# A change to a kernel

A Trainium2 kernel in raw Bass. Each change is traced through the code before it is run; then its result is given, and at the end why.

## The inputs

From the reference program:

~~~python
kernel_name = 'mk_lm_tower_d1_tok_ids768_r4_e644d3'
~~~

The reference program's inputs, by name, type and shape:

~~~text
x: int32 [8, 512]
L0_tok_weight: float32 [8000, 192]
L0_attn_ln1_w: float32 [192]
L0_attn_ln1_b: float32 [192]
L0_attn_ln2_w: float32 [192]
L0_attn_ln2_b: float32 [192]
L0_attn_decay: float32 [192]
L0_attn_first: float32 [192]
L0_attn_Wk_a: float32 [192, 192]
L0_attn_Wv_a: float32 [192, 192]
L0_attn_Wr_a: float32 [192, 192]
L0_attn_Wo_a: float32 [192, 192]
L0_attn_Wk_f: float32 [768, 192]
L0_attn_Wv_f: float32 [192, 768]
L0_attn_Wr_f: float32 [192, 192]
L0_ffn_in_weight: float32 [768, 192]
L0_ffn_in_bias: float32 [768]
L0_ffn_out_weight: float32 [768, 192]
~~~

## The kernel

This version passes the check below. Parts that the changes do not touch are left out, as marked.

~~~python
from contextlib import ExitStack
import concourse.bass as bass
from concourse import mybir
F32 = mybir.dt.float32
F32R = mybir.dt.float32r
I32 = mybir.dt.int32
U32 = mybir.dt.uint32
ALU = mybir.AluOpType
ACT = mybir.ActivationFunctionType
P = 128
EPS = 1e-5
M_START = -1e38
def tower(nc, x, table, ln1_w, ln1_b, ln2_w, ln2_b, decay, first, Wk, Wv, Wr, Wo, Wkf, Wvf, Wrf,
          w_in, b_in, w_out, out):
    B, T = x.shape
    VOCAB, C = table.shape
    HID = Wkf.shape[0]
    NT = T // P
    NH = HID // P
    CB = C - P
    PAIRS = B // 2
    assert T == 512 and P < C <= P + 64 and CB == 64 and HID % P == 0 and B % 2 == 0
    QKV = 5
    H0_SLOTS = 3
    steps = range(-2, PAIRS + 1)
    def has(p):
        return 0 <= p < PAIRS
    CHUNKS = {"qkv": QKV, "mix": NH + 2, "ffn": NH}
# ... lines 29 to 38 left out
    def chunk_end(kind, p, q):
        return chunks_to[norm_no[kind, p, q]]
    def chunk_start(kind, p, q):
        return chunk_end(kind, p, q) - CHUNKS[kind]
# ... lines 43 to 52 left out
    def tile_no(p, j):
        return 3 * p + (0, 2, 1)[j]
    with ExitStack() as ctx:
        def sb(name, shape, dt=F32):
            return ctx.enter_context(nc.sbuf_tensor(name, shape, dt))
        def sem(name):
            return ctx.enter_context(nc.semaphore(name))
# ... lines 60 to 69 left out
        kf_w = sb("kf_w", [P, 4, HID], F32R)
        in_w = sb("in_w", [P, 4, HID], F32R)
# ... lines 72 to 83 left out
        resid = sb("resid", [P, 2, NT, C])
        gate = sb("gate", [P, 2, NT, C])
        normed = sb("normed", [P, 2, NT, C])
        NE = len(norms)
# ... lines 88 to 124 left out
        ps_t = ctx.enter_context(nc.psum_tensor("ps_t", [P, 2, T], F32))
        ps_c = ctx.enter_context(nc.psum_tensor("ps_c", [P, 4, T], F32))
        ps_o = ctx.enter_context(nc.psum_tensor("ps_o", [P, 2, 512], F32))
        RING = 4
# ... lines 129 to 193 left out
        SPLIT_W = {id(qkv_w): nat_qkv_in, id(kf_w): nat_kf_in, id(in_w): nat_in_in}
        PREPS = len(prep) + 2
        def prep_bank(n):
            return ps_c[:, n + 1] if n < 3 else ps_o[:, (n - 3) % 2]
        def splits(k):
            return sum(item[0] in ("split", "rf") for item in prep[:k])
        block = ctx.enter_context(nc.Block())
        @block.sync
        def _(sp):
# ... lines 203 to 219 left out
            sp.dma_start(out_w[:], w_out.rearrange("(m p) c -> p m c", p=P)).then_inc(out_w_in, 16)
            for items, w, copied in ((8, rf_w, mix_halves_in), (8, kf_w, mix_halves_in),
                                     (len(prep), in_w, ffn_halves_in)):
                sp.wait_ge(prep_low, splits(items))
                sp.dma_start(w[0:64, 2:4, :].bitcast(F32), w[64:128, 2:4, :].bitcast(F32)).then_inc(copied, 16)
            for p in range(PAIRS):
                for q in range(2):
                    sp.wait_ge(o_freed, out_no["ffn", p, q] + 2)
                    sp.dma_start(out[2 * p + q].rearrange("(p j) c -> p (j c)", j=NT),
                                 resid[:, q].rearrange("p j c -> p (j c)")).then_inc(out_stored[q], 16)
            for q in range(2):
                sp.wait_ge(out_stored[q], 16 * PAIRS)
        @block.gpsimd
        def _(pool):
# ... lines 234 to 238 left out
            g.memset(minus_half[:], -0.5).then_inc(consts, 1)
            def clear_rows(p):
                if p >= H0_SLOTS:
                    pool.wait_ge(res_ready, 2 * (p - H0_SLOTS) + 2)
                g.memset(h0[:, p % H0_SLOTS], 0.0).then_inc(h0_cleared, 1)
            def gather(p, q):
                b = 2 * p + q
                pool.wait_ge(h0_cleared, p + 1)
                if b == 0:
                    pool.wait_ge(rows_ready, 1)
                for j in range(NT):
                    g.indirect_dma_start(
                        out=h0[:, p % H0_SLOTS, q, j, :], out_offset=None, in_=table,
                        in_offset=bass.IndirectOffsetOnAxis(ap=rows[:, b * NT + j:b * NT + j + 1], axis=0),
                        bounds_check=VOCAB - 1, oob_is_err=False).then_inc(gathered[b], 16)
            def inv_sqrt(kind, p, q):
                e = norm_no[kind, p, q]
                k = 2 if kind == "qkv" else 1
                if e == 0:
                    pool.wait_ge(consts, 2)
                pool.wait_ge(var_ready, e + 1)
                g.tensor_tensor(rstd[:, e, 0:k, :].rearrange("p k j -> p (k j)"),
                                var_arg[:, e, 0:k, :].rearrange("p k j -> p (k j)"),
                                minus_half[:, 0:k * NT], ALU.pow).then_inc(rstd_ready, 1)
            def first_residual(p, q):
                e = norm_no["qkv", p, q]
                pool.wait_ge(shift_ready, e + 1)
                if p:
                    pool.wait_ge(out_stored[q], 16 * p)
                for j in range(NT):
                    ins = g.tensor_scalar(resid[:, q, j, :], h0[:, p % H0_SLOTS, q, j, :],
                                          rstd[:, e, 0, j:j + 1], shift[:, e, 0, j:j + 1], ALU.mult, ALU.add)
                ins.then_inc(x0_ready, 1)
            def second_residual(p, q):
                pool.wait_ge(normed_ready, norm_no["mix", p, q] + 1)
                r = resid[:, q].rearrange("p j c -> p (j c)")
                g.tensor_tensor(r, r, h0[:, p % H0_SLOTS, q].rearrange("p j c -> p (j c)"),
                                ALU.add).then_inc(res_ready, 1)
            def weigh_values(p, j):
                t = tile_no(p, j)
                pool.wait_ge(e_ready, 2 * t + 2)
                if t:
                    pool.wait_ge(st_ready, 4 * t)
                pool.wait_ge(c_freed, taken_to("value", p, j))
                v = val[:, p % 2, j, :].unsqueeze(1).to_broadcast([P, 2, T])
                g.tensor_tensor(ev[:], ex[:, 2:4, :], v, ALU.mult).then_inc(ev_ready, 1)
            def weigh_centre(p, j):
                t = tile_no(p, j)
                pool.wait_ge(w_ready, 2 * t + 2)
                g.tensor_tensor(cen[:, 0, :], cen[:, 1, :], val[:, p % 2, j, :],
                                ALU.mult).then_inc(ecv_ready, 1)
            def weigh_states(p, j, *parts):
                t = tile_no(p, j)
                for n in parts or (0, 1):
                    pool.wait_ge(st_ready, 4 * t + 2 * n + 2)
                    s = st[:, 2 * n:2 * n + 2, :]
                    g.tensor_tensor(s, s, wt[:, t % 2], ALU.mult).then_inc(sw_ready, 1)
            def square(p, q):
                n = chunk_start("mix", p, q)
                for m in range(0, NH, 2):
                    pool.wait_ge(c_freed, n + m + 1)
                    h = hid[:, q, m, :]
                    g.tensor_tensor(h, h, h, ALU.mult).then_inc(even_ready, 1)
            clear_rows(0)
            gather(0, 0)
            gather(0, 1)
            inv_sqrt("qkv", 0, 0)
            inv_sqrt("qkv", 0, 1)
            clear_rows(1)
            gather(1, 0)
            gather(1, 1)
            weigh_values(0, 0)
            weigh_centre(0, 0)
            weigh_states(0, 0)
            inv_sqrt("qkv", 1, 0)
            weigh_values(0, 2)
            inv_sqrt("qkv", 1, 1)
            weigh_centre(0, 2)
            clear_rows(2)
            weigh_states(0, 2)
            first_residual(0, 0)
            gather(2, 0)
            weigh_values(0, 1)
            weigh_centre(0, 1)
            gather(2, 1)
            weigh_states(0, 1)
            inv_sqrt("qkv", 2, 0)
            inv_sqrt("qkv", 2, 1)
            inv_sqrt("mix", 0, 0)
            for s in range(1, PAIRS + 1):
                mix, wkv, nxt = s - 1, s, s + 2
                if has(mix):
                    first_residual(mix, 1)
                    second_residual(mix, 0)
                if has(wkv):
                    weigh_values(wkv, 0)
                if has(mix):
                    inv_sqrt("mix", mix, 1)
                if has(wkv):
                    weigh_centre(wkv, 0)
                    weigh_states(wkv, 0)
                if has(mix):
                    second_residual(mix, 1)
                if has(wkv):
                    weigh_values(wkv, 2)
                if has(mix):
                    square(mix, 0)
                if has(wkv):
                    weigh_centre(wkv, 2)
                    weigh_states(wkv, 2)
                if has(mix):
                    square(mix, 1)
                if has(wkv):
                    weigh_values(wkv, 1)
                if has(nxt) and nxt >= H0_SLOTS:
                    clear_rows(nxt)
                if has(mix):
                    inv_sqrt("ffn", mix, 0)
                if has(wkv):
                    weigh_centre(wkv, 1)
                    weigh_states(wkv, 1)
                if has(nxt) and nxt >= H0_SLOTS:
                    gather(nxt, 0)
                if has(mix):
                    inv_sqrt("ffn", mix, 1)
                if has(nxt):
                    if nxt >= H0_SLOTS:
                        gather(nxt, 1)
                    inv_sqrt("qkv", nxt, 0)
                    inv_sqrt("qkv", nxt, 1)
                if has(wkv):
                    first_residual(wkv, 0)
                    inv_sqrt("mix", wkv, 0)
        @block.scalar
        def _(act):
            a = nc.scalar
            own = [0]
            def after(ins):
                own[0] += 1
                ins.then_inc(act_step, 1)
                act.wait_ge(act_step, own[0])
            def prepare(first_item, last_item):
                for n, (kind, dst, nat, m, sizes, ln) in list(enumerate(prep))[first_item:last_item]:
# ... lines 382 to 386 left out
                    if kind == "split" or kind == "rf":
# ... lines 388 to 391 left out
                        at = m * P
                        sa = 1.0 if ln is None else vec_cols[:, 0, ln:ln + 1]
                        sb_ = 1.0 if ln is None else vec_cols[64:128, 1, ln:ln + 1]
                        a.activation(dst[:, 0, at:at + cols], bank[:, 0:cols], ACT.Identity, scale=sa)\
                            .then_inc(act_step, 1)
# ... lines 397 to 403 left out
                    elif kind == "wo":
# ... lines 405 to 410 left out
                        a.activation(wo_b[64:128, 1, :], bank[64:128, 256:256 + C], ACT.Identity, scale=0.5)\
                            .then_inc(prep_high, 1)
                    else:
                        a.activation(vf_w[:, m:m + 2, :], bank[:, 0:2 * C].rearrange("p (m c) -> p m c", c=C),
                                     ACT.Identity, scale=0.5).then_inc(prep_high, 1)
            def round_high(kind, p, q):
                e = norm_no[kind, p, q]
                act.wait_ge(t_filled, e + 1)
                if e >= 2:
                    act.wait_ge(c_filled, chunks_to[e - 2])
                a.activation(act_a[:, e % 2, 0, :], ps_t[:, 0], ACT.Identity).then_inc(high_ready, 1)
                a.activation(act_b[64:128, e % 2, :], ps_t[64:128, 1], ACT.Identity).then_inc(high_ready, 1)
# ... lines 423 to 446 left out
            def exp_steps(p, j):
                t, part = tile_no(p, j), j // 2
                act.wait_ge(d_ready, 2 * t + 1)
                a.activation(ex[:, 0:2, :], ex[:, 0:2, :], ACT.Exp, bias=wu[:, part, 0:1]).then_inc(e_ready, 1)
                act.wait_ge(d_ready, 2 * t + 2)
                a.activation(ex[:, 2:4, :], ex[:, 2:4, :], ACT.Exp).then_inc(e_ready, 1)
            def exp_weights(p, j):
                t, part = tile_no(p, j), j // 2
                act.wait_ge(w_arg, 2 * t + 1)
                a.activation(wt[:, t % 2], wt[:, t % 2], ACT.Exp).then_inc(w_ready, 1)
                act.wait_ge(w_arg, 2 * t + 2)
                a.activation(cen[:, 1, :], cen[:, 1, :], ACT.Exp, bias=wu[:, part, 1:2])\
                    .then_inc(w_ready, 1)
            def invert(p, j):
                t = tile_no(p, j)
                act.wait_ge(sum_ready, t + 1)
                d = wt[:, t % 2, 1, :]
                after(a.activation(d, d, ACT.Ln))
                a.activation(d, d, ACT.Exp, scale=-1.0).then_inc(rden_ready, 1)
            def take_mix(p, q):
                n = chunk_start("mix", p, q)
                if p:
                    act.wait_ge(o_filled, out_no["ffn", p - 1, q] + 2)
                for m in range(NH):
                    act.wait_ge(c_filled, n + m + 1)
                    a.activation(hid[:, q, m, :], ps_c[:, (n + m) % RING], ACT.Relu, bias=bias_kf[:, m:m + 1])\
                        .then_inc(c_freed, 1)
            def take_gate(p, q, h):
                n = chunk_start("mix", p, q)
                if p and h == 0:
                    act.wait_ge(h1_ready, 2 * p + q - 1)
                act.wait_ge(c_filled, n + NH + h + 1)
                a.activation(gate[:, q, 2 * h:2 * h + 2, :].rearrange("p j c -> p (j c)"),
                             ps_c[:, (n + NH + h) % RING, 0:2 * C], ACT.Tanh, scale=0.5).then_inc(c_freed, 1)
            def take_ffn(p, q):
                n = chunk_start("ffn", p, q)
                act.wait_ge(o_filled, out_no["chan", p, q] + 2)
                for m in range(NH):
                    act.wait_ge(c_filled, n + m + 1)
                    a.activation(hid[:, q, m, :], ps_c[:, (n + m) % RING], ACT.Gelu, bias=b_in_col[:, m:m + 1])\
                        .then_inc(c_freed, 1)
            prepare(0, 5)
            round_high("qkv", 0, 0)
            take_qkv(0, 0)
            round_high("qkv", 0, 1)
            exp_steps(0, 0)
            prepare(5, 7)
# ... lines 494 to 499 left out
            prepare(9, 12)
            round_high("qkv", 1, 0)
            take_qkv(1, 0)
            prepare(12, len(prep))
            round_high("qkv", 1, 1)
            exp_steps(0, 1)
            invert(0, 2)
            take_qkv(1, 1)
            exp_weights(0, 1)
            act.wait_ge(prep_filled, PREPS)
            bank = prep_bank(len(prep))
            a.activation(rf_bias[0:1, :], bank[0:1, 0:C], ACT.Identity).then_inc(act_step, 1)
            own[0] += 1
            a.activation(rf_bias_h[32:33, :].bitcast(F32R), bank[32:33, 0:C], ACT.Identity)\
                .then_inc(prep_high, 1)
            invert(0, 1)
            round_high("qkv", 2, 0)
            for s in range(1, PAIRS + 1):
                mix, wkv, prj, nxt = s - 1, s, s + 1, s + 2
                if has(prj):
                    round_high("qkv", prj, 1)
                    take_qkv(prj, 0)
                if has(wkv):
                    exp_steps(wkv, 0)
                if has(mix):
                    round_high("mix", mix, 0)
                if has(prj):
                    take_qkv(prj, 1)
                if has(wkv):
                    exp_weights(wkv, 0)
                if has(mix) and has(prj):
                    round_high("mix", mix, 1)
                if has(mix):
                    take_mix(mix, 0)
                if has(wkv):
                    exp_steps(wkv, 2)
                if has(mix):
                    take_gate(mix, 0, 0)
                    take_gate(mix, 0, 1)
                if has(mix) and not has(prj):
                    round_high("mix", mix, 1)
                if has(wkv):
                    invert(wkv, 0)
                    exp_weights(wkv, 2)
                if has(mix):
                    take_mix(mix, 1)
                if has(wkv):
                    exp_steps(wkv, 1)
                if has(mix):
                    take_gate(mix, 1, 0)
                    take_gate(mix, 1, 1)
                if has(wkv):
                    invert(wkv, 2)
                    exp_weights(wkv, 1)
                if has(mix):
                    round_high("ffn", mix, 0)
                    take_ffn(mix, 0)
                if has(wkv):
                    invert(wkv, 1)
                if has(mix):
                    round_high("ffn", mix, 1)
                    take_ffn(mix, 1)
                if has(nxt):
                    round_high("qkv", nxt, 0)
        @block.vector
        def _(dve):
            v = nc.vector
            own = [0]
            def step(ins):
                own[0] += 1
                ins.then_inc(dve_step, 1)
                return own[0]
            def after(ins):
                dve.wait_ge(dve_step, step(ins))
            def set_up():
                dve.wait_ge(ids_in, 16)
                after(v.tensor_scalar(id_ok[:], ids[:], 0.0, None, ALU.is_ge))
# ... lines 577 to 602 left out
            def prepare(first_item, last_item):
                for n, (kind, dst, nat, m, sizes, ln) in list(enumerate(prep))[first_item:last_item]:
                    bank = prep_bank(n)
                    if kind not in ("split", "rf"):
                        continue
                    dve.wait_ge(prep_high, n + 1)
                    cols, at = sum(sizes), m * P
                    sa = 1.0 if ln is None else vec_cols[:, 0, ln:ln + 1]
                    sb_ = 1.0 if ln is None else vec_cols[64:128, 1, ln:ln + 1]
                    step(v.scalar_tensor_tensor(dst[:, 1, at:at + cols], bank[:, 0:cols], sa,
                                                dst[:, 0, at:at + cols].bitcast(F32), ALU.mult, ALU.subtract))
                    for half in (1, 0) if n < 3 else (0,):
                        rows_out = slice(0, 64) if half else slice(64, 128)
                        ins = v.scalar_tensor_tensor(dst[rows_out, 3, at:at + cols],
                                                     bank[64:128, 256:256 + cols], sb_,
                                                     dst[64:128, 2, at:at + cols].bitcast(F32),
                                                     ALU.mult, ALU.subtract)
                        if half:
                            step(ins)
                    ins.then_inc(prep_low, 1)
            def statistics(kind, p, q, src):
# ... lines 624 to 633 left out
                v.tensor_scalar(var_arg[:, e, 0, :], var, EPS, None, ALU.add).then_inc(var_ready, 1)
            def normalise(kind, p, q, src):
                e = norm_no[kind, p, q]
                k = 2 if kind == "qkv" else 1
                dve.wait_ge(rstd_ready, e + 1)
                mean = mean_var[:, e, :, 0].unsqueeze(1).to_broadcast([P, k, NT])
                v.scalar_tensor_tensor(shift[:, e, 0:k, :], mean, -1.0, rstd[:, e, 0:k, :],
                                       ALU.mult, ALU.mult).then_inc(shift_ready, 1)
                dve.wait_ge(shift_ready, e + 1)
                if e >= 2:
                    dve.wait_ge(t_filled, e - 1)
                for j in range(NT):
                    ins = v.tensor_scalar(normed[:, e % 2, j, :], src[:, j, :], rstd[:, e, k - 1, j:j + 1],
                                          shift[:, e, k - 1, j:j + 1], ALU.mult, ALU.add)
                    if j < NT - 1:
                        step(ins)
                ins.then_inc(normed_ready, 1)
            def embed_statistics(p, q):
                dve.wait_ge(gathered[2 * p + q], 16 * NT)
                statistics("qkv", p, q, h0[:, p % H0_SLOTS, q])
            def embed_normalise(p, q):
                normalise("qkv", p, q, h0[:, p % H0_SLOTS, q])
            def split_low(kind, p, q):
                e = norm_no[kind, p, q]
                dve.wait_ge(high_ready, 2 * e + 1)
                v.tensor_tensor(act_a[:, e % 2, 1, :], ps_t[:, 0], act_a[:, e % 2, 0, :].bitcast(F32),
                                ALU.subtract).then_inc(low_ready, 1)
                dve.wait_ge(high_ready, 2 * e + 2)
                v.tensor_tensor(act_b[0:64, e % 2, :], ps_t[64:128, 1], act_b[64:128, e % 2, :].bitcast(F32),
                                ALU.subtract).then_inc(low_ready, 1)
# ... lines 664 to 666 left out
            def maxima(p, j):
                t, part, k = tile_no(p, j), j // 2, key[:, p % 2, j, :]
                w = wu[:, part, 0:1].to_broadcast([P, T])
                dve.wait_ge(c_freed, taken_to("key", p, j))
                if t:
                    dve.wait_ge(w_arg, 2 * t - 1)
                step(v.tensor_tensor_scan(mx[:, 1:T + 1], w, k, M_START, ALU.add, ALU.max))
                done = step(v.tensor_tensor_scan(bass.AP(mx, 2 * T, [[2 * (T + 1), P], [-1, T]]),
                                                 w, bass.AP(key, ((p % 2) * 3 + j) * T + T - 1, [[6 * T, P], [-1, T]]),
                                                 M_START, ALU.add, ALU.max))
                dve.wait_ge(dve_step, done)
                v.tensor_tensor(ex[:, 0:2, :], mx_excl, mx_incl, ALU.subtract).then_inc(d_ready, 1)
                v.tensor_tensor(ex[:, 2:4, :], k.unsqueeze(1).to_broadcast([P, 2, T]), mx_incl, ALU.subtract)\
                    .then_inc(d_ready, 1)
            def common_max(p, j):
                t, part, k = tile_no(p, j), j // 2, key[:, p % 2, j, :]
                m = cen[:, 0, :]
                if t:
                    dve.wait_ge(sum_ready, t)
                if t >= 2:
                    dve.wait_ge(z_ready, t - 1)
                after(v.tensor_tensor(m, mx[:, 0:T], mx_b[:, 1:T + 1], ALU.max))
                after(v.scalar_tensor_tensor(m, k, wu[:, part, 1:2], m, ALU.add, ALU.max))
                v.tensor_tensor(wt[:, t % 2], mx_excl, m.unsqueeze(1).to_broadcast([P, 2, T]), ALU.subtract)\
                    .then_inc(w_arg, 1)
                v.tensor_tensor(cen[:, 1, :], k, m, ALU.subtract).then_inc(w_arg, 1)
            def back(tile, offset, count):
                return bass.AP(tile[:].tensor, offset, [[tile[:].ap[0][0], P], [-1, count]])
            def scans(p, j):
                t = tile_no(p, j)
                for n, (data, base) in enumerate(((ev, 0), (ex, 2 * T))):
                    if n == 0:
                        dve.wait_ge(ev_ready, t + 1)
                    src = ev[:, 0, :] if n == 0 else ex[:, 2, :]
                    v.tensor_tensor_scan(st[:, 2 * n, 1:T], ex[:, 0, 0:T - 1], src[:, 0:T - 1], 0.0,
                                         ALU.mult, ALU.add).then_inc(st_ready, 1)
                    v.tensor_tensor_scan(back(st, (2 * n + 1) * T + T - 2, T - 1),
                                         back(ex, T + T - 1, T - 1), back(data, base + T + T - 1, T - 1), 0.0,
                                         ALU.mult, ALU.add).then_inc(st_ready, 1)
            def sums(p, j):
                t = tile_no(p, j)
                dve.wait_ge(sw_ready, 2 * t + 2)
                dve.wait_ge(ecv_ready, t + 1)
                s = st[:].rearrange("p (n d) t -> p n d t", d=2)
                after(v.tensor_tensor(wt[:, t % 2], s[:, :, 0, :], s[:, :, 1, :], ALU.add))
                v.tensor_tensor(wt[:, t % 2], wt[:, t % 2], cen[:], ALU.add).then_inc(sum_ready, 1)
            def gated(p, j):
                t = tile_no(p, j)
                dve.wait_ge(rden_ready, t + 1)
                dve.wait_ge(c_freed, taken_to("receptance", p, j))
                y, r = wt[:, t % 2, 0, :], rec[:, p % 2, j, :]
                after(v.tensor_tensor(y, y, wt[:, t % 2, 1, :], ALU.mult))
                if p:
                    dve.wait_ge(o_filled, out_no["attn", p - 1, min(j, 1)] + 2)
                v.scalar_tensor_tensor(mixed[:, j, :], r, 1.0, y, ALU.add, ALU.mult).then_inc(z_ready, 1)
            def add_attention(p, q):
                n = out_no["attn", p, q]
                dve.wait_ge(x0_ready, 2 * p + q + 1)
                for h in range(2):
                    dve.wait_ge(o_filled, n + h + 1)
                    r = resid[:, q, 2 * h:2 * h + 2, :].rearrange("p j c -> p (j c)")
                    v.tensor_tensor(r, ps_o[:, h, 0:2 * C], r, ALU.add).then_inc(o_freed, 1)
                dve.wait_ge(o_freed, n + 2)
                statistics("mix", p, q, resid[:, q])
            def square(p, q):
                n = chunk_start("mix", p, q)
                for m in range(1, NH, 2):
                    dve.wait_ge(c_freed, n + m + 1)
                    h = hid[:, q, m, :]
                    v.tensor_tensor(h, h, h, ALU.mult).then_inc(odd_ready, 1)
            def add_channel_mix(p, q):
                n = out_no["chan", p, q]
                dve.wait_ge(c_freed, chunk_end("mix", p, q))
                for h in range(2):
                    dve.wait_ge(o_filled, n + h + 1)
                    g = gate[:, q, 2 * h:2 * h + 2, :].rearrange("p j c -> p (j c)")
                    v.scalar_tensor_tensor(g, g, 1.0, ps_o[:, h, 0:2 * C], ALU.add, ALU.mult).then_inc(o_freed, 1)
                dve.wait_ge(o_freed, n + 2)
                dve.wait_ge(res_ready, 2 * p + q + 1)
                r = resid[:, q].rearrange("p j c -> p (j c)")
                v.tensor_tensor(r, r, gate[:, q].rearrange("p j c -> p (j c)"), ALU.add).then_inc(h1_ready, 1)
                dve.wait_ge(h1_ready, 2 * p + q + 1)
                statistics("ffn", p, q, resid[:, q])
            def add_ffn(p, q):
                n = out_no["ffn", p, q]
                for h in range(2):
                    dve.wait_ge(o_filled, n + h + 1)
                    r = resid[:, q, 2 * h:2 * h + 2, :].rearrange("p j c -> p (j c)")
                    v.tensor_tensor(r, ps_o[:, h, 0:2 * C], r, ALU.add).then_inc(o_freed, 1)
            def fold_channel_biases():
                dve.wait_ge(nat_kf_in, 16)
                for m in range(NH):
                    fold_bias(bias_kf, nat_kf, ln2b_all, m)
                step(v.tensor_copy(ln2b_rep[:, 0, :], vec_cols[:, 0, 4:5].to_broadcast([P, P])))
                step(v.memset(ln2b_rep[0:64, 1, :], 0.0))
                v.tensor_copy(ln2b_rep[64:128, 1, :], vec_cols[64:128, 1, 4:5].to_broadcast([64, P]))\
                    .then_inc(bias_ready, 1)
            set_up()
            set_edges()
            embed_statistics(0, 0)
            prepare(0, 1)
            embed_normalise(0, 0)
            prepare(1, 3)
            embed_statistics(0, 1)
            split_low("qkv", 0, 0)
            dve.wait_ge(lnb_in, 32)
            dve.wait_ge(nat_qkv_in, 16 * 7)
            for m in range(QKV):
                fold_bias(bias_qkv, nat_qkv, ln1b_all, m)
            v.tensor_scalar(bias_half[:], bias_qkv[:], 0.5, None, ALU.mult).then_inc(bias_ready, 1)
            embed_normalise(0, 1)
            prepare(3, 5)
            maxima(0, 0)
            split_low("qkv", 0, 1)
            common_max(0, 0)
            scans(0, 0)
            prepare(5, 7)
            embed_statistics(1, 0)
            maxima(0, 2)
            sums(0, 0)
            embed_statistics(1, 1)
            common_max(0, 2)
            embed_normalise(1, 0)
            prepare(7, 9)
            scans(0, 2)
            gated(0, 0)
            split_low("qkv", 1, 0)
            embed_normalise(1, 1)
            maxima(0, 1)
            prepare(9, len(prep))
            sums(0, 2)
            fold_channel_biases()
            split_low("qkv", 1, 1)
            common_max(0, 1)
            gated(0, 2)
            scans(0, 1)
            dve.wait_ge(prep_high, len(prep) + 1)
            v.tensor_tensor(rf_bias[32:33, :], prep_bank(len(prep))[32:33, 0:C],
                            rf_bias_h[32:33, :], ALU.subtract).then_inc(prep_low, 1)
            embed_statistics(2, 0)
            embed_statistics(2, 1)
            add_attention(0, 0)
            embed_normalise(2, 0)
            embed_normalise(2, 1)
            sums(0, 1)
            gated(0, 1)
            split_low("qkv", 2, 0)
            for s in range(1, PAIRS + 1):
                mix, wkv, prj, nxt = s - 1, s, s + 1, s + 2
                if has(prj):
                    split_low("qkv", prj, 1)
                if has(mix):
                    normalise("mix", mix, 0, resid[:, 0])
                if has(wkv):
                    maxima(wkv, 0)
                if has(mix):
                    add_attention(mix, 1)
                if has(wkv):
                    common_max(wkv, 0)
                if has(mix):
                    split_low("mix", mix, 0)
                    normalise("mix", mix, 1, resid[:, 1])
                if has(wkv):
                    scans(wkv, 0)
                    maxima(wkv, 2)
                if has(mix):
                    split_low("mix", mix, 1)
                if has(wkv):
                    sums(wkv, 0)
                    common_max(wkv, 2)
                    scans(wkv, 2)
                    gated(wkv, 0)
                if has(mix):
                    square(mix, 0)
                if has(wkv):
                    maxima(wkv, 1)
                    sums(wkv, 2)
                    common_max(wkv, 1)
                if has(mix):
                    square(mix, 1)
                    add_channel_mix(mix, 0)
                if has(wkv):
                    scans(wkv, 1)
                if has(mix):
                    normalise("ffn", mix, 0, resid[:, 0])
                if has(wkv):
                    gated(wkv, 2)
                if has(mix):
                    split_low("ffn", mix, 0)
                    add_channel_mix(mix, 1)
                if has(wkv):
                    sums(wkv, 1)
                if has(mix):
                    normalise("ffn", mix, 1, resid[:, 1])
                if has(nxt):
                    embed_statistics(nxt, 0)
                    embed_statistics(nxt, 1)
                if has(mix):
                    split_low("ffn", mix, 1)
                if has(nxt):
                    embed_normalise(nxt, 0)
                    embed_normalise(nxt, 1)
                if has(wkv):
                    gated(wkv, 1)
                if has(mix):
                    add_ffn(mix, 0)
                if has(wkv):
                    add_attention(wkv, 0)
                if has(nxt):
                    split_low("qkv", nxt, 0)
                if has(mix):
                    add_ffn(mix, 1)
        @block.tensor
        def _(pe):
            mm = nc.tensor.matmul
            def turn(dst, src, rows_in):
                return nc.tensor.transpose(dst, src, ident[0:rows_in, 0:rows_in])
            def prepare(first_item, last_item):
                for n, (kind, dst, nat, m, sizes, ln) in list(enumerate(prep))[first_item:last_item]:
                    bank = prep_bank(n)
                    if kind == "split":
                        sem_in = SPLIT_W[id(dst)]
                        pe.wait_ge(sem_in, 16 * 7 if sem_in is nat_qkv_in else 16)
                    else:
                        pe.wait_ge({"wo": nat_wo_in, "rf": nat_rf_in, "vf": nat_vf_in}[kind], 32)
                    if n >= 5:
                        pe.wait_ge(prep_high, n - 1)
                        pe.wait_ge(prep_low, splits(n - 1))
                    at = 0
                    if kind == "vf":
                        for i in range(2):
                            c = slice((m + i) * P, (m + i + 1) * P)
                            turn(bank[:, i * C:i * C + P], nat[:, 0, c], P)
                            ins = turn(bank[:, i * C + P:i * C + C], nat[0:CB, 1, c], CB)
                    else:
                        for i, size in enumerate(sizes):
                            turn(bank[:, at:at + size], nat[0:size, m + i, 0:P], size)
# ... lines 904 to 906 left out
            def transposes(kind, p, q):
                e = norm_no[kind, p, q]
                pe.wait_ge(normed_ready, e + 1)
                if e:
                    pe.wait_ge(low_ready, 2 * e)
                for j in range(NT):
                    cols = slice(j, T, NT) if kind == "qkv" else slice(j * P, (j + 1) * P)
                    turn(ps_t[:, 0, cols], normed[:, e % 2, j, 0:P], P)
                    ins = turn(ps_t[:, 1, cols], normed[:, e % 2, j, C - P:C], P)
                ins.then_inc(t_filled, 1)
            def project(kind, p, q, w, chunks):
                e = norm_no[kind, p, q]
                n = chunk_start(kind, p, q)
                pe.wait_ge(low_ready, 2 * e + 2)
                high, low, b = act_a[:, e % 2, 0, :], act_a[:, e % 2, 1, :], act_b[:, e % 2, :]
                for m in range(chunks):
                    if n + m >= RING:
                        pe.wait_ge(c_freed, n + m + 1 - RING)
                    o, c = ps_c[:, (n + m) % RING], slice(m * P, (m + 1) * P)
                    mm(o, w[:, 0, c], high, start=True, stop=False)
                    mm(o, w[:, 1, c], high, start=False, stop=False)
                    mm(o, w[:, 0, c], low, start=False, stop=False)
                    mm(o, w[:, 2, c], b, start=False, stop=False)
                    mm(o, w[:, 3, c], b, start=False, stop=True).then_inc(c_filled, 1)
            def gate_rows(p, q, halves=(0, 1)):
                e = norm_no["mix", p, q]
                n = chunk_start("mix", p, q) + NH
                for h in halves:
                    pe.wait_ge(c_freed, n + h + 1 - RING)
                    for i in range(2):
                        tok = slice((2 * h + i) * P, (2 * h + i + 1) * P)
                        o = ps_c[:, (n + h) % RING, i * C:(i + 1) * C]
                        high, low, b = act_a[:, e % 2, 0, tok], act_a[:, e % 2, 1, tok], act_b[:, e % 2, tok]
                        mm(o, high, rf_w[:, 0, :], start=True, stop=False)
                        mm(o, high, rf_w[:, 1, :], start=False, stop=False)
                        mm(o, low, rf_w[:, 0, :], start=False, stop=False)
                        mm(o, b, rf_w[:, 2, :], start=False, stop=False)
                        mm(o, b, rf_w[:, 3, :], start=False, stop=False)
                        ins = mm(o, rf_pick[:], rf_bias[:], start=False, stop=True)
                    ins.then_inc(c_filled, 1)
            def attention_out(p, q):
                n = out_no["attn", p, q]
                pe.wait_ge(z_ready, tile_no(p, 1 if q else 2) + 1)
                for h in range(2):
                    if n + h >= 2:
                        pe.wait_ge(o_freed, n + h - 1)
                    for i in range(2):
                        o, tok = ps_o[:, h, i * C:(i + 1) * C], slice(2 * h + i, T, NT)
                        mm(o, mixed[:, q, tok], wo_a[:], start=True, stop=False)
                        ins = mm(o, mixed[:, 2, tok], wo_b[:, q, :], start=False, stop=True)
                    ins.then_inc(o_filled, 1)
            def hidden_out(kind, p, q, w, tiles, chunk_ready):
                n = out_no[kind, p, q]
                for j in tiles:
# ... lines 961 to 969 left out
                    if i == 1:
                        ins.then_inc(o_filled, 1)
            def channel_out(p, q, tiles=range(NT)):
                hidden_out("chan", p, q, vf_w, tiles, lambda m: (odd_ready if m % 2 else even_ready,
                                                                 (2 * p + q) * NH // 2 + m // 2 + 1))
            def ffn_out(p, q):
                hidden_out("ffn", p, q, out_w, range(NT),
                           lambda m: (c_freed, chunk_start("ffn", p, q) + m + 1))
            pe.wait_ge(consts, 1)
            pe.wait_ge(vecs_in, 16 * 6)
# ... lines 980 to 983 left out
            pe.wait_ge(prep_low, splits(3))
            project("qkv", 0, 0, qkv_w, QKV)
            transposes("qkv", 0, 1)
            prepare(5, 7)
            project("qkv", 0, 1, qkv_w, QKV)
            prepare(7, 12)
            transposes("qkv", 1, 0)
            project("qkv", 1, 0, qkv_w, QKV)
            prepare(12, len(prep))
            transposes("qkv", 1, 1)
            project("qkv", 1, 1, qkv_w, QKV)
            pe.wait_ge(bias_ready, 2)
            pe.wait_ge(prep_high, len(prep))
            pe.wait_ge(prep_low, splits(len(prep) - 1))
            o = prep_bank(len(prep))[:, 0:C]
            mm(o, ln2b_rep[:, 0, :], nat_rf_t[:, 0, :], start=True, stop=False)
            mm(o, ln2b_rep[:, 1, :], nat_rf_t[:, 1, :], start=False, stop=True).then_inc(prep_filled, 1)
            pe.wait_ge(prep_low, splits(len(prep)) + 1)
            pe.wait_ge(out_w_in, 16)
            attention_out(0, 0)
            transposes("qkv", 2, 0)
            for s in range(1, PAIRS + 1):
                mix, wkv, prj, nxt = s - 1, s, s + 1, s + 2
                if has(prj):
                    transposes("qkv", prj, 1)
                if has(prj) and has(mix):
                    attention_out(mix, 1)
                if has(prj):
                    project("qkv", prj, 0, qkv_w, QKV)
                if has(mix):
                    transposes("mix", mix, 0)
                if has(mix) and not has(prj):
                    attention_out(mix, 1)
                if has(prj):
                    project("qkv", prj, 1, qkv_w, QKV)
                if has(mix) and has(prj):
                    transposes("mix", mix, 1)
                if mix == 0:
                    pe.wait_ge(mix_halves_in, 16 * 2)
                if has(mix):
                    project("mix", mix, 0, kf_w, NH)
                    gate_rows(mix, 0)
                if has(mix) and not has(prj):
                    transposes("mix", mix, 1)
                if has(mix):
                    project("mix", mix, 1, kf_w, NH)
                    channel_out(mix, 0)
                    gate_rows(mix, 1)
                    channel_out(mix, 1, range(NT - 1))
                    transposes("ffn", mix, 0)
                    channel_out(mix, 1, [NT - 1])
                if mix == 0:
                    pe.wait_ge(ffn_halves_in, 16)
                if has(mix):
                    project("ffn", mix, 0, in_w, NH)
                    transposes("ffn", mix, 1)
                    ffn_out(mix, 0)
                    project("ffn", mix, 1, in_w, NH)
                if has(wkv):
                    attention_out(wkv, 0)
                if has(nxt):
                    transposes("qkv", nxt, 0)
                if has(mix):
                    ffn_out(mix, 1)
_INS = ["x", "L0_tok_weight", "L0_attn_ln1_w", "L0_attn_ln1_b", "L0_attn_ln2_w", "L0_attn_ln2_b",
        "L0_attn_decay", "L0_attn_first", "L0_attn_Wk_a", "L0_attn_Wv_a", "L0_attn_Wr_a", "L0_attn_Wo_a",
        "L0_attn_Wk_f", "L0_attn_Wv_f", "L0_attn_Wr_f", "L0_ffn_in_weight", "L0_ffn_in_bias",
        "L0_ffn_out_weight"]
def kernel(**inputs):
    import numpy as _np
    import concourse.bacc as _bacc
    from concourse import mybir as _mybir
    from concourse.bass_utils import run_bass_kernel_spmd as _run
    nc = _bacc.Bacc("TRN2", target_bir_lowering=False, num_devices=1)
    arrays, args = {}, []
    for name in _INS:
        a = _np.ascontiguousarray(inputs[name])
        arrays[f"in_{name}"] = a
        args.append(nc.dram_tensor(f"in_{name}", a.shape, _mybir.dt.from_np(a.dtype), kind="ExternalInput").ap())
    shape = tuple(inputs["x"].shape) + (inputs["L0_tok_weight"].shape[1],)
    out = nc.dram_tensor("out", shape, _mybir.dt.float32, kind="ExternalOutput").ap()
# ... lines 1065 to 1068 left out
~~~

## The check

Each version is built for the chip and then run in the instruction-level simulator with its race detector on. The run must end, and the outputs must be finite and agree with the reference within bounds. A version can fail by a data race, a semaphore race, a deadlock, NaN or inf, wrong values, a read of memory that it has not written, or a refusal by the build. The simulator fills memory that was never written with NaN and refuses most reads of bytes that still belong to an earlier tile. The race detector takes semaphore waits and drains, with what follows from them, as order. Queue order serves between TensorE's matmuls and transposes, except in the row-tile case below; on another engine it does not order a compute instruction's write after an earlier compute instruction's read, whatever the distance. It also counts as data races, when nothing orders them, two engines on one PSUM bank and 32-partition quadrant, reads included; two matmuls from different row tiles of one tiling mode into one bank and quadrant; and two Pool instructions in which different Q7 cores both read or both write the same 16 partitions, the cores being counted from each operand's start partition. A wait on an engine's compute instruction covers its earlier compute instructions. Most reads of SBUF or PSUM bytes last written under another tensor's name are refused, padding included.

## Change 1, to the kernel above

~~~diff
--- before.py
+++ after.py
@@ -305,6 +305,7 @@
             inv_sqrt("qkv", 0, 0)
             inv_sqrt("qkv", 0, 1)
             clear_rows(1)
+            clear_rows(2)
             gather(1, 0)
             gather(1, 1)
             weigh_values(0, 0)
@@ -313,54 +314,46 @@
             inv_sqrt("qkv", 1, 0)
             weigh_values(0, 2)
             inv_sqrt("qkv", 1, 1)
+            gather(2, 0)
             weigh_centre(0, 2)
-            clear_rows(2)
             weigh_states(0, 2)
+            gather(2, 1)
             first_residual(0, 0)
-            gather(2, 0)
             weigh_values(0, 1)
             weigh_centre(0, 1)
-            gather(2, 1)
-            weigh_states(0, 1)
             inv_sqrt("qkv", 2, 0)
             inv_sqrt("qkv", 2, 1)
+            weigh_states(0, 1)
             inv_sqrt("mix", 0, 0)
             for s in range(1, PAIRS + 1):
                 mix, wkv, nxt = s - 1, s, s + 2
-                if has(mix):
-                    first_residual(mix, 1)
-                    second_residual(mix, 0)
+                first_residual(mix, 1)
+                second_residual(mix, 0)
                 if has(wkv):
                     weigh_values(wkv, 0)
-                if has(mix):
-                    inv_sqrt("mix", mix, 1)
+                inv_sqrt("mix", mix, 1)
                 if has(wkv):
                     weigh_centre(wkv, 0)
                     weigh_states(wkv, 0)
-                if has(mix):
-                    second_residual(mix, 1)
+                second_residual(mix, 1)
                 if has(wkv):
                     weigh_values(wkv, 2)
-                if has(mix):
-                    square(mix, 0)
+                square(mix, 0)
                 if has(wkv):
                     weigh_centre(wkv, 2)
                     weigh_states(wkv, 2)
-                if has(mix):
-                    square(mix, 1)
+                square(mix, 1)
                 if has(wkv):
                     weigh_values(wkv, 1)
                 if has(nxt) and nxt >= H0_SLOTS:
                     clear_rows(nxt)
-                if has(mix):
-                    inv_sqrt("ffn", mix, 0)
+                inv_sqrt("ffn", mix, 0)
                 if has(wkv):
                     weigh_centre(wkv, 1)
                     weigh_states(wkv, 1)
                 if has(nxt) and nxt >= H0_SLOTS:
                     gather(nxt, 0)
-                if has(mix):
-                    inv_sqrt("ffn", mix, 1)
+                inv_sqrt("ffn", mix, 1)
                 if has(nxt):
                     if nxt >= H0_SLOTS:
                         gather(nxt, 1)
@@ -463,11 +456,11 @@
                 d = wt[:, t % 2, 1, :]
                 after(a.activation(d, d, ACT.Ln))
                 a.activation(d, d, ACT.Exp, scale=-1.0).then_inc(rden_ready, 1)
-            def take_mix(p, q):
+            def take_mix(p, q, chunks=range(NH)):
                 n = chunk_start("mix", p, q)
-                if p:
+                if p and 0 in chunks:
                     act.wait_ge(o_filled, out_no["ffn", p - 1, q] + 2)
-                for m in range(NH):
+                for m in chunks:
                     act.wait_ge(c_filled, n + m + 1)
                     a.activation(hid[:, q, m, :], ps_c[:, (n + m) % RING], ACT.Relu, bias=bias_kf[:, m:m + 1])\
                         .then_inc(c_freed, 1)
@@ -512,53 +505,50 @@
             own[0] += 1
             a.activation(rf_bias_h[32:33, :].bitcast(F32R), bank[32:33, 0:C], ACT.Identity)\
                 .then_inc(prep_high, 1)
+            round_high("qkv", 2, 0)
             invert(0, 1)
-            round_high("qkv", 2, 0)
             for s in range(1, PAIRS + 1):
                 mix, wkv, prj, nxt = s - 1, s, s + 1, s + 2
                 if has(prj):
                     round_high("qkv", prj, 1)
                     take_qkv(prj, 0)
+                else:
+                    round_high("mix", mix, 0)
                 if has(wkv):
                     exp_steps(wkv, 0)
-                if has(mix):
+                if has(prj):
                     round_high("mix", mix, 0)
                 if has(prj):
                     take_qkv(prj, 1)
                 if has(wkv):
                     exp_weights(wkv, 0)
-                if has(mix) and has(prj):
+                if has(prj):
                     round_high("mix", mix, 1)
-                if has(mix):
-                    take_mix(mix, 0)
+                take_mix(mix, 0)
                 if has(wkv):
                     exp_steps(wkv, 2)
-                if has(mix):
-                    take_gate(mix, 0, 0)
-                    take_gate(mix, 0, 1)
-                if has(mix) and not has(prj):
+                if not has(prj):
                     round_high("mix", mix, 1)
+                take_gate(mix, 0, 0)
+                take_gate(mix, 0, 1)
+                take_mix(mix, 1, range(2))
                 if has(wkv):
                     invert(wkv, 0)
                     exp_weights(wkv, 2)
-                if has(mix):
-                    take_mix(mix, 1)
+                take_mix(mix, 1, range(2, NH))
                 if has(wkv):
                     exp_steps(wkv, 1)
-                if has(mix):
-                    take_gate(mix, 1, 0)
-                    take_gate(mix, 1, 1)
+                take_gate(mix, 1, 0)
+                take_gate(mix, 1, 1)
                 if has(wkv):
                     invert(wkv, 2)
                     exp_weights(wkv, 1)
-                if has(mix):
-                    round_high("ffn", mix, 0)
-                    take_ffn(mix, 0)
+                round_high("ffn", mix, 0)
+                take_ffn(mix, 0)
                 if has(wkv):
                     invert(wkv, 1)
-                if has(mix):
-                    round_high("ffn", mix, 1)
-                    take_ffn(mix, 1)
+                round_high("ffn", mix, 1)
+                take_ffn(mix, 1)
                 if has(nxt):
                     round_high("qkv", nxt, 0)
         @block.vector
@@ -793,89 +783,80 @@
             split_low("qkv", 1, 0)
             embed_normalise(1, 1)
             maxima(0, 1)
+            sums(0, 2)
             prepare(9, len(prep))
-            sums(0, 2)
+            split_low("qkv", 1, 1)
             fold_channel_biases()
-            split_low("qkv", 1, 1)
             common_max(0, 1)
             gated(0, 2)
             scans(0, 1)
+            embed_statistics(2, 0)
             dve.wait_ge(prep_high, len(prep) + 1)
             v.tensor_tensor(rf_bias[32:33, :], prep_bank(len(prep))[32:33, 0:C],
                             rf_bias_h[32:33, :], ALU.subtract).then_inc(prep_low, 1)
-            embed_statistics(2, 0)
             embed_statistics(2, 1)
+            embed_normalise(2, 0)
             add_attention(0, 0)
-            embed_normalise(2, 0)
             embed_normalise(2, 1)
+            split_low("qkv", 2, 0)
             sums(0, 1)
             gated(0, 1)
-            split_low("qkv", 2, 0)
             for s in range(1, PAIRS + 1):
                 mix, wkv, prj, nxt = s - 1, s, s + 1, s + 2
                 if has(prj):
                     split_low("qkv", prj, 1)
-                if has(mix):
-                    normalise("mix", mix, 0, resid[:, 0])
+                normalise("mix", mix, 0, resid[:, 0])
+                if not has(prj):
+                    split_low("mix", mix, 0)
                 if has(wkv):
                     maxima(wkv, 0)
-                if has(mix):
-                    add_attention(mix, 1)
+                add_attention(mix, 1)
                 if has(wkv):
                     common_max(wkv, 0)
-                if has(mix):
+                if has(prj):
                     split_low("mix", mix, 0)
-                    normalise("mix", mix, 1, resid[:, 1])
+                normalise("mix", mix, 1, resid[:, 1])
                 if has(wkv):
                     scans(wkv, 0)
                     maxima(wkv, 2)
-                if has(mix):
-                    split_low("mix", mix, 1)
+                split_low("mix", mix, 1)
                 if has(wkv):
                     sums(wkv, 0)
                     common_max(wkv, 2)
                     scans(wkv, 2)
                     gated(wkv, 0)
-                if has(mix):
-                    square(mix, 0)
+                square(mix, 0)
                 if has(wkv):
                     maxima(wkv, 1)
                     sums(wkv, 2)
                     common_max(wkv, 1)
-                if has(mix):
-                    square(mix, 1)
-                    add_channel_mix(mix, 0)
+                square(mix, 1)
+                add_channel_mix(mix, 0)
                 if has(wkv):
                     scans(wkv, 1)
-                if has(mix):
-                    normalise("ffn", mix, 0, resid[:, 0])
+                normalise("ffn", mix, 0, resid[:, 0])
                 if has(wkv):
                     gated(wkv, 2)
-                if has(mix):
-                    split_low("ffn", mix, 0)
-                    add_channel_mix(mix, 1)
+                split_low("ffn", mix, 0)
+                add_channel_mix(mix, 1)
                 if has(wkv):
                     sums(wkv, 1)
-                if has(mix):
-                    normalise("ffn", mix, 1, resid[:, 1])
+                normalise("ffn", mix, 1, resid[:, 1])
                 if has(nxt):
                     embed_statistics(nxt, 0)
                     embed_statistics(nxt, 1)
-                if has(mix):
-                    split_low("ffn", mix, 1)
+                split_low("ffn", mix, 1)
                 if has(nxt):
                     embed_normalise(nxt, 0)
                     embed_normalise(nxt, 1)
                 if has(wkv):
                     gated(wkv, 1)
-                if has(mix):
-                    add_ffn(mix, 0)
+                add_ffn(mix, 0)
                 if has(wkv):
                     add_attention(wkv, 0)
                 if has(nxt):
                     split_low("qkv", nxt, 0)
-                if has(mix):
-                    add_ffn(mix, 1)
+                add_ffn(mix, 1)
         @block.tensor
         def _(pe):
             mm = nc.tensor.matmul
@@ -1010,41 +991,36 @@
                     attention_out(mix, 1)
                 if has(prj):
                     project("qkv", prj, 0, qkv_w, QKV)
-                if has(mix):
-                    transposes("mix", mix, 0)
-                if has(mix) and not has(prj):
+                transposes("mix", mix, 0)
+                if not has(prj):
                     attention_out(mix, 1)
                 if has(prj):
                     project("qkv", prj, 1, qkv_w, QKV)
-                if has(mix) and has(prj):
+                if has(prj):
                     transposes("mix", mix, 1)
                 if mix == 0:
                     pe.wait_ge(mix_halves_in, 16 * 2)
-                if has(mix):
-                    project("mix", mix, 0, kf_w, NH)
-                    gate_rows(mix, 0)
-                if has(mix) and not has(prj):
+                project("mix", mix, 0, kf_w, NH)
+                if not has(prj):
                     transposes("mix", mix, 1)
-                if has(mix):
-                    project("mix", mix, 1, kf_w, NH)
-                    channel_out(mix, 0)
-                    gate_rows(mix, 1)
-                    channel_out(mix, 1, range(NT - 1))
-                    transposes("ffn", mix, 0)
-                    channel_out(mix, 1, [NT - 1])
+                gate_rows(mix, 0)
+                project("mix", mix, 1, kf_w, NH)
+                channel_out(mix, 0)
+                gate_rows(mix, 1)
+                channel_out(mix, 1, range(NT - 1))
+                transposes("ffn", mix, 0)
+                channel_out(mix, 1, [NT - 1])
                 if mix == 0:
                     pe.wait_ge(ffn_halves_in, 16)
-                if has(mix):
-                    project("ffn", mix, 0, in_w, NH)
-                    transposes("ffn", mix, 1)
-                    ffn_out(mix, 0)
-                    project("ffn", mix, 1, in_w, NH)
+                project("ffn", mix, 0, in_w, NH)
+                transposes("ffn", mix, 1)
+                ffn_out(mix, 0)
+                project("ffn", mix, 1, in_w, NH)
                 if has(wkv):
                     attention_out(wkv, 0)
                 if has(nxt):
                     transposes("qkv", nxt, 0)
-                if has(mix):
-                    ffn_out(mix, 1)
+                ffn_out(mix, 1)
 _INS = ["x", "L0_tok_weight", "L0_attn_ln1_w", "L0_attn_ln1_b", "L0_attn_ln2_w", "L0_attn_ln2_b",
         "L0_attn_decay", "L0_attn_first", "L0_attn_Wk_a", "L0_attn_Wv_a", "L0_attn_Wr_a", "L0_attn_Wo_a",
         "L0_attn_Wk_f", "L0_attn_Wv_f", "L0_attn_Wr_f", "L0_ffn_in_weight", "L0_ffn_in_bias",
~~~

### Trace

1. Hunks in order.
- Pool prologue: `clear_rows(2)`, `gather(2, 0)` and `gather(2, 1)` move earlier (`h0` slot 2, `h0_cleared`, `gathered[4]`, `gathered[5]`). `weigh_states(0, 1)` moves after two `inv_sqrt` calls (`st`, `sw_ready`, `rstd_ready`).
- Loop guards `has(mix)` are dropped on Pool, ACT, DVE and PE, except in `if has(prj) and has(mix)` on PE.
- ACT: `take_mix` gains `chunks`, and q=1 is split into 0..1 and 2..NH-1 around `invert(wkv, 0)` and `exp_weights(wkv, 2)`. `round_high("qkv", 2, 0)` goes ahead of `invert(0, 1)`. Without prj, both mix `round_high` calls come earlier.
- DVE prologue: `sums(0, 2)` before `prepare(9, ...)`, `split_low("qkv", 1, 1)` before the bias folding, `embed_statistics(2, 0)` before the `rf_bias` subtract, `embed_normalise(2, 0)` before `add_attention(0, 0)`, `split_low("qkv", 2, 0)` before `sums(0, 1)`. Loop: without prj, `split_low("mix", mix, 0)` precedes `maxima`.
- PE: without prj, `transposes("mix", mix, 1)` precedes `gate_rows(mix, 0)`.

2. Guards. `for s in range(1, PAIRS + 1)` gives mix = 0 .. PAIRS-1, so `has(mix)` is always true. Dropping it changes nothing. `if has(mix) and not has(prj)` becomes `if not has(prj)`, which is equal.

3. Early clear. Slot 2 has p=2 < 3, so there is no res_ready wait and no earlier user. Can `gather(1, 0)`, waiting for h0_cleared >= 2, be satisfied by slot 2's clear instead? The three memsets are one Pool queue's increments, and by the check a wait on an engine's compute instruction covers its earlier compute instructions, so 2 means slots 0 and 1. `gather(2, q)` waits for 3. The slots are disjoint bytes. `embed_statistics(2, q)` waits `gathered[...]` at 64, all four DMAs in full, as the Trainium skill's DMA page demands. Each b has its own semaphore.

4. Pool prologue for a cycle. `weigh_values(0, 1)` (t=2) needs e_ready 6, st_ready 8 and the c_freed count from `taken_to`. `weigh_centre(0, 1)` needs w_ready 6, from `common_max(0, 1)` then `exp_weights(0, 1)`. Next `inv_sqrt("qkv", 2, 0)` needs var_ready 5 and the next 6. DVE gives 5 after `scans(0, 1)`, whose ev_ready 3 comes from `weigh_values(0, 1)`, already issued. For 6, DVE passes `prep_high` >= len+1: ACT `rf_bias_h`, after `exp_weights(0, 1)` and PE's prep_filled. PE needs bias_ready 2, from `fold_channel_biases`, earlier on DVE. Nothing there needs sw_ready 6. Then `weigh_states(0, 1)` runs, and DVE's `sums(0, 1)` comes later still. No cycle.

5. DVE `sums(0, 2)` early. It waits sw_ready 4 and ecv_ready 2: Pool `weigh_centre(0, 2)` needs w_ready 4, ACT's `exp_weights(0, 2)`. That call lies in left-out lines 494 to 499, but it is issued on ACT before `prepare(9, 12)`, since the printed tail after those lines lacks it while `invert(0, 2)` stands there. So it cannot wait for DVE's `prepare(9, ...)` through ACT order. Its w_arg is from `common_max(0, 2)`, earlier on DVE. `st_ready` 8 comes from `scans(0, 2)`, earlier. Does the next write of `st`, in `scans(0, 1)`, stay ordered after the read here? `common_max(0, 1)` waits sum_ready 2 in between.

6. `split_low("qkv", 1, 1)`, e=3, waits high_ready 7 and 8. ACT's `round_high` follows `prepare(12, len)`, whose DVE part is issued earlier. It needs t_filled 4 from PE, which needs low_ready 6 (`split_low("qkv", 1, 0)`, earlier), and c_freed from `take_qkv(1, 0)`, before on ACT. None needs the folded bias, which PE awaits only after `project("qkv", 1, 1)`. That order is live.

7. `embed_normalise(2, 0)`, e=4: rstd_ready 5 as in step 4, and t_filled 3 guards `normed[:, 0]`. `t_filled` 3 is `transposes("qkv", 1, 0)`, long past. Then `add_attention(0, 0)`: x0_ready 1 from `first_residual(0, 0)`, which stands before `weigh_values(0, 1)` on Pool; o_filled from `attention_out(0, 0)`, waiting z_ready 2 (`gated(0, 2)`, earlier) and the `prep_low` of the rf_bias subtract, also earlier. Statistics order remains e=4, 5, 6, so var_ready and rstd_ready counts keep their meaning.

8. ACT `round_high("qkv", 2, 0)` before `invert(0, 1)`. It waits t_filled 5: PE `transposes("qkv", 2, 0)` after `attention_out(0, 0)`, with normed_ready 5 and low_ready 8, all reached without `invert(0, 1)`. Its c_filled wait names e=2's chunks, so `act_a[:, 0]` is free. DVE `split_low("qkv", 2, 0)` waits high_ready 9 and 10, then `sums(0, 1)` and `gated(0, 1)` with rden_ready 3 from the later invert. The orders agree on both engines. The `after` count in invert is advanced by the `own[0] += 1` beside rf_bias, which still precedes it.

9. Loop with no prj, s = PAIRS-1. DVE `normalise("mix", mix, 0)` then `split_low` needs `round_high("mix", mix, 0)`, now first on ACT. That needs PE `transposes("mix", mix, 0)`, PE's first call after the former trip's `ffn_out(mix-1, 1)`, whose ps_o needs frees by `add_attention(wkv, 0)` and `add_ffn`, issued before on DVE. Its own normed_ready is met by the preceding normalise. Live. At s = PAIRS the wkv parts vanish, and the same chain holds.

10. PE `transposes("mix", mix, 1)` before the gates. `project("mix", mix, 0)` needs frees of its own early chunks, given by `take_mix(mix, 0)`, which needs only that project's fills; ACT reaches it through `exp_weights(wkv, 0)`, needing `common_max` after `add_attention(mix, 1)`, whose `attention_out(mix, 1)` precedes project on PE. The transposes need normed_ready for mix 1 (DVE, with Pool's `inv_sqrt("mix", mix, 1)` after `weigh_values(wkv, 0)`) and low_ready 2e, `split_low("mix", mix, 0)`. None needs a gate. They write only `ps_t`; gate_rows reads `act_a` of the other parity.
ACT's `round_high("mix", mix, 1)` now follows `exp_steps(wkv, 2)`, whose `maxima(wkv, 2)` comes before `split_low("mix", mix, 1)` on DVE. Then the gates: `gate_rows` needs c_freed up to start+NH-2 from chunks already taken. No cycle.

11. Split `take_mix(mix, 1)`. The first part has `0 in chunks`, so the guard on `hid[:, 1]` against the previous ffn stands; the second part follows on the same queue. Its c_filled needs `project("mix", mix, 1)`, hence `split_low("mix", mix, 1)`, which DVE issues before `sums(wkv, 0)` and `gated(wkv, 0)`. So could ACT wait for something behind `invert(wkv, 0)`? The project needs c_freed only from earlier takes and gates, ahead on ACT. The first gated that needs the invert comes after split_low. The c_freed order stays n, n+1, and so on; `square` on DVE and Pool still counts correctly. With the two first chunks freed, later chunks proceed once ACT passes exp_weights, which needs `common_max(wkv, 2)`, before `gated` on DVE.

12. PSUM overlap: round_high's second part reads `ps_t` bank 1 while split_low reads bank 0; bank 1 waits for high_ready 2e+2. New transposes wait low_ready 2e. `statistics`, `hidden_out` and `taken_to` are left out in part; no printed line makes the reorder depend on them.

13. Weighing: no operand is new, and every moved wait has its producer earlier in a consistent order. The riskiest new access is ACT's early read of ps_t by `round_high("mix", mix, 1)` without prj, closed by `act.wait_ge(t_filled, e + 1)` with PE's transposes moved likewise. A deadlock hidden in the left-out lines is the leftover risk. The forecast is a pass.

Verdict before the run: it passes the check (chance of passing: 88 in 100).

### Result

The version passed the check.

## Why change 1 passed

A near version deadlocked:

~~~text
DeadlockException: Deadlock detected!
simulate(): machine quiescent with 9 timeline(s) still parked — deadlock:
  Core 0: ACT waits for DVE, DVE waits for ACT.
  Core 0: ACT is stuck at I-933 (Activation, kernel.py:443): d_ready (Sem147) is 18 and must be >= 19. DVE I-2056 (TensorTensor, kernel.py:665) would add 1, but comes 5 instructions after I-2048, where DVE is stuck; 5 more instructions would add to it.
  Core 0: DVE is stuck at I-2048 (TensorTensor, kernel.py:646): high_ready (Sem139) is 32 and must be >= 33. ACT I-938 (Activation, kernel.py:414) would add 1, but comes 3 instructions after I-933, where ACT is stuck; 15 more instructions would add to it.
[cut]
~~~

From that version to this one:

~~~diff
--- before.py
+++ after.py
@@ -513,7 +513,10 @@
                     round_high("qkv", prj, 1)
                     take_qkv(prj, 0)
+                else:
+                    round_high("mix", mix, 0)
                 if has(wkv):
                     exp_steps(wkv, 0)
-                round_high("mix", mix, 0)
+                if has(prj):
+                    round_high("mix", mix, 0)
                 if has(prj):
                     take_qkv(prj, 1)
~~~

The riskiest place is trip s = PAIRS-1, where wkv still exists and prj does not. DVE now issues `split_low("mix", mix, 0)` before `maxima(wkv, 0)`. The split waits `dve.wait_ge(high_ready, 2 * e + 1)`, which `round_high("mix", mix, 0)` on ACT raises, while `exp_steps(wkv, 0)` on ACT waits `act.wait_ge(d_ready, 2 * t + 1)`, which `maxima` raises. ACT must therefore round first. The `else:` branch with `round_high("mix", mix, 0)` ahead of `exp_steps` does this. When prj exists, both engines keep the old order, maxima before split and exp_steps before round.

The near version lacks that branch and rounds after `exp_steps`. Its message shows the circle. ACT I-933 needs d_ready 19, so 2t+1 = 19 and t = 9, which is pair 3, j = 0. DVE I-2056, five instructions behind the stuck I-2048, would add it. I-2048 needs high_ready 33, so e = 16, and ACT I-938 behind I-933 would add it. Each queue stops at its wait, so neither moves. The rule is in the code and the message: two in-order queues need one mutual order of producers and waits. The rounding itself waits only for PE: `t_filled` from `transposes("mix", mix, 0)` and older `c_filled` counts.

The trace in hindsight. The forecast was right. Step 9 decided it, by noting that the rounding is "now first on ACT". It did not spell out the circle through `exp_steps(wkv, 0)` and `maxima(wkv, 0)`, and step 13 named `round_high("mix", mix, 1)` as riskiest instead.

Step 10 is false in saying that `take_mix(mix, 0)` "needs only that project's fills". For mix above 0 it also waits `o_filled` for `out_no["ffn", p - 1, q] + 2`, which `ffn_out(mix-1, 0)` supplies earlier on PE. Step 11 is too wide in saying that the project "needs c_freed only from earlier takes and gates": `pe.wait_ge(c_freed, n + m + 1 - RING)` asks this of its first RING chunks, while any chunk from m = 4 on waits for frees of the project's own chunks. The first two chunks, which the first part of `take_mix` awaits, do not.

Step 5 placed `exp_weights(0, 2)` in left-out ACT lines by inference from the printed calls, without seeing it. Step 12 left `statistics`, `hidden_out` and `taken_to` open. The pass settles these for the simulator's run; a run on a chip is not run.

To carry over. When a wait-bearing call is moved ahead of another on one engine only in some trips, check in exactly those trips that the partner engine issues the matching producer before its own wait on the overtaken call.
